# A change to a kernel

A Trainium2 kernel in raw Bass. Each change is traced through the code before it is run; then its result is given, and at the end why.

## The inputs

From the reference program:

~~~python
kernel_name = 'mk_seq_preln_d1_jaxref_r8_a2981b'
_drawn_inputs = setup_inputs
def setup_inputs(seed: int=0):
    np.random.seed(seed)
    _w = jnp.asarray
    def _L0_attn_setup():
        import jax, jax.numpy as jnp
        import numpy as np
        D_K, D_MODEL, NUM_HEADS = (64, 128, 16)
        def _xavier(key, shape):
            fan_in, fan_out = (shape[-2], shape[-1])
            limit = float(np.sqrt(6.0 / (fan_in + fan_out)))
            return jax.random.uniform(key, shape, jnp.float32, -limit, limit)
        key = jax.random.key(seed)
        kx, kq, kk, kv, ko = jax.random.split(key, 5)
        x = jax.random.normal(kx, (2, 256, D_MODEL), dtype=jnp.float32)
        w_q = _xavier(kq, (NUM_HEADS, D_MODEL, D_K))
        w_k = _xavier(kk, (NUM_HEADS, D_MODEL, D_K))
        w_v = _xavier(kv, (NUM_HEADS, D_MODEL, D_K))
        w_o = _xavier(ko, (NUM_HEADS * D_K, D_MODEL))
        return {'x': x, 'w_q': w_q, 'w_k': w_k, 'w_v': w_v, 'w_o': w_o}
    _L0_attn_in = _L0_attn_setup()
    def _L0_ffn_setup():
        import math
        import jax, jax.numpy as jnp
        import numpy as np
        B, S, D, F, E = (8, 256, 128, 512, 8)
        CAPACITY_FACTOR = 1.0
        key = jax.random.key(seed)
        k1, k2, k3, k4 = jax.random.split(key, 4)
        x = jax.random.normal(k1, (B, S, D), dtype=jnp.float32)
        Wr = jax.random.normal(k2, (D, E), dtype=jnp.float32) * (1.0 / math.sqrt(D))
        W1 = jax.random.normal(k3, (E, D, F), dtype=jnp.float32) * (1.0 / math.sqrt(D))
        W2 = jax.random.normal(k4, (E, F, D), dtype=jnp.float32) * (1.0 / math.sqrt(F))
        return {'x': x, 'Wr': Wr, 'W1': W1, 'W2': W2}
    _L0_ffn_in = _L0_ffn_setup()
    _d = {'L0_attn_x': _L0_attn_in['x'], 'L0_attn_w_q': _L0_attn_in['w_q'], 'L0_attn_w_k': _L0_attn_in['w_k'], 'L0_attn_w_v': _L0_attn_in['w_v'], 'L0_attn_w_o': _L0_attn_in['w_o'], 'L0_ffn_Wr': _L0_ffn_in['Wr'], 'L0_ffn_W1': _L0_ffn_in['W1'], 'L0_ffn_W2': _L0_ffn_in['W2']}
    _x0 = _d['L0_attn_x']
    _d['L0_attn_x'] = jax.random.normal(jax.random.fold_in(jax.random.key(seed), 1), (4, 1024, 128), dtype=_x0.dtype)
    del _x0
    return _d
def setup_inputs(seed=0):
    import zlib
    import numpy as np
    out = dict(_drawn_inputs(seed))
    spreads = {}
    factors = {}
    for name, (base, spread) in spreads.items():
        noise = np.random.default_rng([zlib.crc32(name.encode()), seed]).standard_normal(out[name].shape)
        drawn = base * np.exp(spread * noise) if base else spread * noise
        out[name] = jnp.asarray(drawn.astype(out[name].dtype))
    for name, factor in factors.items():
        out[name] = (out[name] * factor).astype(out[name].dtype)
    return out
~~~

## The kernel

This version passes the check below. Parts that the changes do not touch are left out, as marked.

~~~python
from contextlib import ExitStack
import concourse.bass as bass
from concourse import mybir
F32 = mybir.dt.float32
F32R = mybir.dt.float32r
I32 = mybir.dt.int32
U32 = mybir.dt.uint32
BF16 = mybir.dt.bfloat16
ALU = mybir.AluOpType
ACT = mybir.ActivationFunctionType
AX_X = mybir.AxisListType.X
P = 128
HALF = 512
EPS = 1e-5
QK_AT = {0: 0, 1: 1, 3: 2, 5: 3}
V_AT = {7: 0, 8: 1}
SUM_AT = {10: 0, 12: 1}
WO_AT = {17: 0, 21: 1}
C_AT = {23: 0, 29: 1}
RECIP_AT = {11 + n: divmod(n, 4) for n in range(8)}
MAX_AT = {4: 1, 5: 1, 6: 1, 7: 2, 8: 2, 9: 2, 10: 1, **{u: 1 for u in range(11, 19)},
          19: 2, 20: 1, 21: 2, 22: 1, 23: 2, 24: 1, 25: 2, 26: 1, 27: 2}
UNITS = 32
def max_units(u):
    first = sum(n for v, n in MAX_AT.items() if v < u)
    return range(first, first + MAX_AT.get(u, 0))
def block_kernel(nc, x_in, w_q, w_k, w_v, w_o, w_r, w_1, w_2, out):
    B, S, D = x_in.shape
    H, _, DK = w_q.shape
    E, _, F = w_1.shape
    T = B * S
    TT = T // P
    QT = S // P
    KT = S // P
    PAIRS = B * H // 2
    HP = H // 2
    CAP = -(-T // E)
    FC = F // P
    ST = CAP // P
    SCALE = 1.0 / float(DK) ** 0.5
    NB = 8
    KB = DK + NB
    RING = 4
    assert D == P and 2 * DK == P and 2 * HALF == S and QT == NB and CAP == HALF and PAIRS % 2 == 0
    assert sum(MAX_AT.values()) == UNITS == 4 * KT
    x_t = x_in.rearrange("b (n p) d -> b p n d", p=P)
    out_t = out.rearrange("b (n p) d -> b p n d", p=P)
    wq_d = w_q.rearrange("h d k -> d h k")
# ... lines 49 to 51 left out
    slots_d = nc.dram_tensor("tokens_by_slot", (E * CAP + T, D), F32, kind="Internal").ap()
    made_d = nc.dram_tensor("outputs_by_slot", (E * CAP, D), F32, kind="Internal").ap()
    with ExitStack() as ctx:
        def sb(name, shape, dt=F32):
            return ctx.enter_context(nc.sbuf_tensor(name, shape, dt))
        def sem(name):
            return ctx.enter_context(nc.semaphore(name))
# ... lines 59 to 73 left out
        with ExitStack() as later:
            def sb_later(name, shape):
                return later.enter_context(nc.sbuf_tensor(name, shape, F32))
# ... lines 77 to 82 left out
        kA = [[sb(f"kA{i}{p}", [P, S], F32R) for p in range(2)] for i in range(2)]
        qA = [[sb(f"qA{i}{p}", [P, S], F32R) for p in range(2)] for i in range(2)]
        kB = [[sb(f"kB{i}{p}", [KB, S], F32R) for p in range(2)] for i in range(2)]
        qB = [[sb(f"qB{i}{p}", [KB, S], F32R) for p in range(2)] for i in range(2)]
# ... lines 87 to 90 left out
        V = [sb(f"V{i}", [P, KT * P]) for i in range(2)]
# ... lines 92 to 99 left out
        def P_tile(kt, p, half):
            at = ((kt % RING) * 2 + p) * S + half * HALF
            return ring[:, at:at + HALF]
        ps_s = [ctx.enter_context(nc.psum_tensor(f"ps_s{i}", [P, HALF], F32)) for i in range(2)]
        ps_m = [ctx.enter_context(nc.psum_tensor(f"ps_m{i}", [P, HALF], F32)) for i in range(2)]
        ps_z = [ctx.enter_context(nc.psum_tensor(f"ps_z{i}", [P, HALF], F32)) for i in range(2)]
        ps_x = [ctx.enter_context(nc.psum_tensor(f"ps_x{i}", [P, HALF], F32)) for i in range(2)]
# ... lines 107 to 120 left out
        hT_ready = sem("hT_ready")
        qk_done = sem("qk_done")
        qk_cast = sem("qk_cast")
        qk_low = sem("qk_low")
        v_done = sem("v_done")
        v_copied = sem("v_copied")
        m_done = sem("m_done")
# ... lines 128 to 130 left out
        c_placed = sem("c_placed")
        scores_ready = sem("scores_ready")
        exp_done = sem("exp_done")
# ... lines 134 to 137 left out
        recip_done = sem("recip_done")
        z_ready = sem("z_ready")
        wo_done = sem("wo_done")
        wo_added = sem("wo_added")
# ... lines 142 to 164 left out
        def h_tok(b):
            return ring[:, b * S:(b + 1) * S]
        h2T = ring[:, T:2 * T]
        square = ring[:, T:T + S]
        yg = ring[:, T:2 * T]
        block = ctx.enter_context(nc.Block())
        PAIR_LOOP = (PAIRS - 2) // 2
        @block.sync
        def _(sp):
            for b in range(B):
                sp.dma_start(x2[:, b * S:(b + 1) * S].rearrange("p (n d) -> p n d", d=D),
                             x_t[b]).then_inc(x_loaded[b], 16)
            sp.dma_start(wr[:, :], w_r).then_inc(wr_loaded, 16)
            def load_weights(j, par):
                hp, b = j % HP, j // HP
                view = wst[par][:, 0:4 * DK].rearrange("p (h t k) -> p h t k", h=2, t=2)
                sp.wait_ge(hT_ready, 2 * b + 2)
                sp.dma_start(view[:, :, 0, :], wq_d[:, bass.ds(2 * hp, 2), :]).then_inc(w_loaded[par], 16)
                sp.dma_start(view[:, :, 1, :], wk_d[:, bass.ds(2 * hp, 2), :]).then_inc(w_loaded[par], 16)
                sp.dma_start(wst[par][:, 4 * DK:6 * DK].rearrange("p (h k) -> p h k", h=2),
                             wv_d[:, bass.ds(2 * hp, 2), :]).then_inc(w_loaded[par], 16)
                sp.dma_start(hTs[par][:, :], hT[:, bass.ds(b * S, S)]).then_inc(w_loaded[par], 16)
            def load_wo(j, par):
                sp.dma_start(wo[par][:, :].rearrange("p (o d) -> p o d", o=1),
                             wo_d[:, bass.ds(j % HP, 1), :]).then_inc(wo_loaded[par], 16)
            def loads(j, par):
                sp.wait_ge(v_done, 2 * j - 2)
                load_weights(j, par)
                sp.wait_ge(wo_done, 2 * j - 2)
                load_wo(j, par)
            for j in range(2):
                load_weights(j, j)
                load_wo(j, j)
            sp.wait_ge(dve_consts, 4)
            for n in range(E * CAP // S):
                sp.dma_start(slots_d[n * S:(n + 1) * S, :].rearrange("(p n) d -> p (n d)", p=P),
                             zeros[:, :]).then_inc(zeroed, 16)
            with sp.Fori(0, PAIR_LOOP) as i:
                for q in range(2):
                    loads(2 * i + 2 + q, q)
            sp.wait_ge(scores_ready, UNITS * PAIRS)
            sp.dma_start(w1_sb[:, :].rearrange("p (e f) -> p e f", e=E),
                         w_1.rearrange("e d f -> d e f")).then_inc(w1_loaded, 16)
            for c in range(FC):
                sp.dma_start(w2_sb[:, c * E * D:(c + 1) * E * D].rearrange("p (e d) -> p e d", e=E),
                             w_2.rearrange("e (c p) d -> c p e d", p=P)[c]).then_inc(w2_loaded, 16)
            def store_made(e):
                sp.wait_ge(ye_copied, e + 1)
                sp.dma_start(made_d[e * CAP:(e + 1) * CAP, :].rearrange("(n p) d -> p n d", p=P),
                             ye[e % 2][:, :].rearrange("p (n d) -> p n d", d=D)).then_inc(ye_stored[e % 2], 16)
            sp.wait_ge(scattered, 16 * TT)
            for e in range(E):
                if e >= 2:
                    sp.wait_ge(xe_turned, e - 1)
                sp.dma_start(xe[e % 2][:, :].rearrange("p (n d) -> p n d", d=D),
                             slots_d[e * CAP:(e + 1) * CAP, :].rearrange("(n p) d -> p n d", p=P)
                             ).then_inc(xe_loaded[e % 2], 16)
                if e >= 2:
                    store_made(e - 2)
            store_made(E - 2)
            store_made(E - 1)
            for b in range(B):
                sp.wait_ge(out_ready, QT * (b + 1))
                sp.dma_start(out_t[b], x2[:, b * S:(b + 1) * S].rearrange("p (n d) -> p n d", d=D)
                             ).then_inc(stored, 16)
            sp.wait_ge(stored, 16 * B)
        @block.gpsimd
        def _(pool):
            pool.wait_ge(dve_consts, 3)
            pool.affine_select(out=ident[:, :], in_=ident[:, :], compare_op=ALU.is_equal, fill=0.0,
                               base=0, pattern=[[-1, P]], channel_multiplier=1).then_inc(consts, 1)
            pool.affine_select(out=rowmask[:, :].rearrange("p (t q) -> p t q", q=P),
                               in_=rowmask[:, :].rearrange("p (t q) -> p t q", q=P),
                               compare_op=ALU.is_equal, fill=0.0, base=-DK,
                               pattern=[[-1, NB], [0, P]], channel_multiplier=1).then_inc(consts, 1)
            pool.affine_select(out=upper[:, :], in_=upper[:, :], compare_op=ALU.is_gt, fill=0.0,
                               base=0, pattern=[[1, P]], channel_multiplier=-1).then_inc(consts, 1)
            pool.iota(token_no[:, :], pattern=[[P, TT]], base=0, channel_multiplier=1,
                      allow_small_or_imprecise_dtypes=True).then_inc(consts, 1)
            pool.iota(iota_e, pattern=[[0, TT], [1, E]], base=0, channel_multiplier=0,
                      allow_small_or_imprecise_dtypes=True).then_inc(consts, 1)
            for b in range(B):
                pool.wait_ge(h_ready, b + 1)
                pool.tensor_tensor(x2[:, b * S:(b + 1) * S], x2[:, b * S:(b + 1) * S], h_tok(b),
                                   ALU.add).then_inc(residual_ready, 1)
            def add_up(j, par):
                for kt in range(1, KT):
                    for p in range(2):
                        a = acc[par][:, p * S:(p + 1) * S]
                        n = 2 * (kt - 1) + p
                        pool.wait_ge(exp_done, UNITS * j + 4 * kt + 3 + p)
                        if kt > 1:
                            pool.wait_ge(summed, 14 * j + n - 1)
                        before = a if kt > 1 else ring[:, p * S:(p + 1) * S]
                        now = ring[:, ((kt % RING) * 2 + p) * S:((kt % RING) * 2 + p + 1) * S]
                        pool.tensor_tensor(a, before, now, ALU.add).then_inc(summed, 1)
            add_up(0, 0)
            with pool.Fori(0, PAIR_LOOP) as i:
                for q in range(2):
                    add_up(2 * i + 1 + q, (1 + q) % 2)
            add_up(PAIRS - 1, (PAIRS - 1) % 2)
            pool.wait_ge(index_ready, 1)
            pool.wait_ge(zeroed, 16 * (E * CAP // S))
            for t in range(TT):
                pool.indirect_dma_start(
                    out=slots_d, out_offset=bass.IndirectOffsetOnAxis(ap=scatter_at[:, t:t + 1].bitcast(U32), axis=0),
                    in_=ring[:, t * D:(t + 1) * D], in_offset=None,
                ).then_inc(scattered, 16)
            for n in range(2):
                pool.wait_ge(ye_stored[n], 16 * (E // 2))
            pool.wait_ge(logits_done, 1)
            for t in range(TT):
                pool.indirect_dma_start(
                    out=yg[:, t * D:(t + 1) * D], out_offset=None, in_=made_d,
                    in_offset=bass.IndirectOffsetOnAxis(ap=gather_at[:, t:t + 1].bitcast(U32), axis=0),
                ).then_inc(gathered, 16)
        @block.scalar
        def _(act):
            def squares_and_root(n):
                act.wait_ge(centred, n + 1)
                act.activation(square, h_tok(n % B), ACT.Square).then_inc(squared, 1)
                act.wait_ge(var_ready, n + 1)
                act.activation(stats[:, 3 * QT:4 * QT], stats[:, 2 * QT:3 * QT], ACT.Sqrt).then_inc(root_ready, 1)
            def copy_turned(n, into, done, turned):
                act.wait_ge(turned, n + 1)
                act.activation(into[:, n * HALF:(n + 1) * HALF], ps_x[n % 2][:, :], ACT.Copy).then_inc(done, 1)
            for b in range(B):
                squares_and_root(b)
                copy_turned(2 * b, hT, hT_ready, h_turned)
                copy_turned(2 * b + 1, hT, hT_ready, h_turned)
            def cast_qk(j, par, use):
                p, half = divmod(use, 2)
                c = slice(half * HALF, (half + 1) * HALF)
                b = ps_x[use % 2]
                act.wait_ge(qk_done, 4 * j + use + 1)
                act.activation(qA[par][p][0:DK, c], b[0:DK, :], ACT.Copy)
                act.activation(kA[par][p][DK:P, c], b[DK:P, :], ACT.Copy)
                act.activation(qA[par][p][DK:P, c], b[0:DK, :], ACT.Copy)
                act.activation(kB[par][p][0:DK, c], b[DK:P, :], ACT.Copy).then_inc(qk_cast, 1)
            def copy_v(j, par, half):
                act.wait_ge(v_done, 2 * j + half + 1)
                act.activation(V[par][:, half * HALF:(half + 1) * HALF], ps_x[half][:, :],
                               ACT.Copy).then_inc(v_copied, 1)
            def copy_z(j, half):
                act.wait_ge(pv_done, 2 * KT * (j + 1) - 1 + half)
                act.activation(zr[:, half * HALF:(half + 1) * HALF], ps_z[half][:, :], ACT.Copy).then_inc(z_copied, 1)
            def unit(j, u, first):
                kt, half, p = u // 4, (u // 2) % 2, u % 2
                if not (first and kt < RING):
                    was = kt - RING if kt >= RING else kt - RING + KT
                    back = j if kt >= RING else j - 1
                    if p == 0:
                        act.wait_ge(pv_done, 2 * KT * back + 2 * was + half + 1)
                    if half == 0:
                        act.wait_ge(summed, 14 * back + 2 * (max(was, 1) - 1) + p + 1)
                act.wait_ge(scores_ready, UNITS * j + u + 1)
                act.activation(P_tile(kt, p, half), ps_s[u % 2][:, :], ACT.Exp, scale=SCALE).then_inc(exp_done, 1)
            def pair(j, par, first=False, last=False):
                for u in range(UNITS):
                    unit(j, u, first)
                    if not last and u in QK_AT:
                        cast_qk(j + 1, 1 - par, QK_AT[u])
                    if not last and u in V_AT:
                        copy_v(j + 1, 1 - par, V_AT[u])
                    if not first and u in (2, 4):
                        copy_z(j - 1, u // 2 - 1)
            for use in range(4):
                cast_qk(0, 0, use)
            for half in range(2):
                copy_v(0, 0, half)
            act.wait_ge(residual_ready, B)
            pair(0, 0, first=True)
            with act.Fori(0, PAIR_LOOP) as i:
                for q in range(2):
                    pair(2 * i + 1 + q, (1 + q) % 2)
            pair(PAIRS - 1, (PAIRS - 1) % 2, last=True)
            for half in range(2):
                copy_z(PAIRS - 1, half)
            for b in range(B):
                squares_and_root(B + b)
            for n in range(2 * B):
                copy_turned(n, h2T, h2T_ready, h2_turned)
            act.wait_ge(shifted, 1)
            act.activation(ex, ex, ACT.Exp).then_inc(route_exp, 1)
            def copy_made(e):
                act.wait_ge(down_done, e + 1)
                if e >= 2:
                    act.wait_ge(ye_stored[e % 2], 16 * (e // 2))
                act.activation(ye[e % 2][:, :], ps_z[e % 2][:, :], ACT.Copy).then_inc(ye_copied, 1)
# ... lines 354 to 362 left out
        def _(dve):
# ... lines 364 to 374 left out
            def then(ins):
                steps[0] += 1
                ins.then_inc(chain, 1)
                dve.wait_ge(chain, steps[0])
            def stat(k):
                return stats[:, k * QT:(k + 1) * QT]
            def norm(n, b):
                x3 = x2[:, b * S:(b + 1) * S].rearrange("p (t d) -> p t d", d=D)
                h3 = h_tok(b).rearrange("p (t d) -> p t d", d=D)
                def wide(a):
                    return a.rearrange("p (t o) -> p t o", o=1).to_broadcast([P, QT, D])
                then(dve.tensor_reduce(stat(0), x3, AX_X, ALU.add))
                then(dve.tensor_scalar(stat(1), stat(0), 1.0 / D, None, ALU.mult))
                dve.tensor_tensor(h3, x3, wide(stat(1)), ALU.subtract).then_inc(centred, 1)
                dve.wait_ge(squared, n + 1)
                then(dve.tensor_reduce(stat(0), square.rearrange("p (t d) -> p t d", d=D), AX_X, ALU.add))
                dve.tensor_scalar(stat(2), stat(0), 1.0 / D, EPS, ALU.mult, ALU.add).then_inc(var_ready, 1)
                dve.wait_ge(root_ready, n + 1)
                then(dve.reciprocal(stat(4), stat(3)))
                then(dve.tensor_tensor(stat(5), stat(4), stat(4), ALU.mult))
                then(dve.tensor_tensor(stat(6), stat(5), stat(2), ALU.mult))
                then(dve.tensor_scalar(stat(5), stat(6), -0.5, 1.5, ALU.mult, ALU.add))
                then(dve.tensor_tensor(stat(7), stat(5), stat(4), ALU.mult))
                dve.tensor_tensor(h3, h3, wide(stat(7)), ALU.mult).then_inc(h_ready, 1)
            for b in range(B):
                dve.wait_ge(x_loaded[b], 16)
                norm(b, b)
            def low_qk(j, par, use):
                p, half = divmod(use, 2)
                c = slice(half * HALF, (half + 1) * HALF)
                b = ps_x[use % 2]
                dve.wait_ge(qk_cast, 4 * j + use + 1)
                dve.tensor_tensor(qB[par][p][0:DK, c], b[0:DK, :], qA[par][p][0:DK, c].bitcast(F32), ALU.subtract)
                dve.tensor_tensor(kA[par][p][0:DK, c], b[DK:P, :], kA[par][p][DK:P, c].bitcast(F32),
                                  ALU.subtract).then_inc(qk_low, 1)
            def reduce_max(j, m):
                p, qt, kh = m // 16, (m // 2) % 8, m % 2
                dve.wait_ge(m_done, UNITS * j + m + 1)
                dve.tensor_reduce(mxp[p][:, qt, kh:kh + 1], ps_m[m % 2][:, :], AX_X, ALU.max).then_inc(maxed, 1)
                if m % 16 == 15:
                    dve.wait_ge(maxed, UNITS * j + m + 1)
                    dve.tensor_reduce(mxw[p][:, DK:KB], mxp[p][:, :, :], AX_X, ALU.max).then_inc(mx_ready, 1)
            def place_max(j, par, p):
                dve.wait_ge(c_done, 2 * j + p + 1)
                rows = ps_x[p][DK:KB, 0:P].rearrange("r (o q) -> r o q", o=1).to_broadcast([NB, QT, P])
                dve.tensor_tensor(qB[par][p][DK:KB, :].rearrange("r (t q) -> r t q", q=P), rows,
                                  rowmask[DK:KB, :].rearrange("r (t q) -> r t q", q=P), ALU.mult).then_inc(c_placed, 1)
            def recip(j, half, quarter):
                c = half * HALF + quarter * P
                if quarter == 0:
                    dve.wait_ge(sums_done, 2 * j + half + 1)
                dve.reciprocal(rc[:, c:c + P], ps_x[half][:, quarter * P:(quarter + 1) * P]).then_inc(recip_done, 1)
                if quarter == 3:
                    dve.wait_ge(recip_done, 8 * j + 4 * half + 4)
                    dve.wait_ge(z_copied, 2 * j + half + 1)
                    d = slice(half * HALF, (half + 1) * HALF)
                    dve.tensor_tensor(zT[:, d], zr[:, d], rc[:, d], ALU.mult).then_inc(z_ready, 1)
            def add_wo(j, g):
                dve.wait_ge(wo_done, 2 * j + g + 1)
                at = x2[:, bass.ds((j // HP) * S + g * HALF, HALF)]
                dve.tensor_tensor(at, ps_x[g][:, :], at, ALU.add).then_inc(wo_added, 1)
            def pair(j, par, first=False, last=False):
                for u in range(UNITS):
                    if not last:
                        for m in max_units(u):
                            reduce_max(j + 1, m)
                        if u in QK_AT:
                            low_qk(j + 1, 1 - par, QK_AT[u])
                    if not first:
                        if u in RECIP_AT:
                            recip(j - 1, *RECIP_AT[u])
                        if u in WO_AT:
                            add_wo(j - 1, WO_AT[u])
                    if not last and u in C_AT:
                        place_max(j + 1, 1 - par, C_AT[u])
            for use in range(4):
                low_qk(0, 0, use)
            for m in range(UNITS):
                reduce_max(0, m)
            for p in range(2):
                place_max(0, 0, p)
            dve.wait_ge(residual_ready, B)
            pair(0, 0, first=True)
            with dve.Fori(0, PAIR_LOOP) as i:
                for q in range(2):
                    pair(2 * i + 1 + q, (1 + q) % 2)
            pair(PAIRS - 1, (PAIRS - 1) % 2, last=True)
            for n in range(8):
                recip(PAIRS - 1, *divmod(n, 4))
            for g in range(2):
                add_wo(PAIRS - 1, g)
            dve.wait_ge(wo_added, 2 * PAIRS)
            for b in range(B):
                norm(B + b, b)
            def wide(a):
                return a.rearrange("p (t o) -> p t o", o=1).to_broadcast([P, TT, E])
# ... lines 471 to 512 left out
        def _(pe):
            pe.wait_ge(consts, 5)
            pe.wait_ge(dve_consts, 12)
            for b in range(B):
                pe.wait_ge(h_ready, b + 1)
                for g in range(2):
                    n = 2 * b + g
                    if n >= 2:
                        pe.wait_ge(hT_ready, n - 1)
                    for i in range(4):
                        t = 4 * g + i
                        mm = pe.transpose(ps_x[g][:, i * P:(i + 1) * P], h_tok(b)[:, t * D:(t + 1) * D], ident[:, :])
                    mm.then_inc(h_turned, 1)
            def project_qk(j, par, use, bank_free):
                p, half = divmod(use, 2)
                if use == 0:
                    pe.wait_ge(w_loaded[par], 64 * (j // 2) + 64)
                bank_free()
                pe.matmul(ps_x[use % 2][:, :], wst[par][:, p * P:(p + 1) * P],
                          hTs[par][:, half * HALF:(half + 1) * HALF], start=True, stop=True).then_inc(qk_done, 1)
            def project_v(j, par, half):
                pe.wait_ge(qk_low, 4 * j + 3 + half)
                for i in range(4):
                    t = 4 * half + i
                    mm = pe.matmul(ps_x[half][:, i * P:(i + 1) * P], hTs[par][:, t * P:(t + 1) * P],
                                   wst[par][:, 4 * DK:6 * DK], start=True, stop=True)
                mm.then_inc(v_done, 1)
            def max_scores(j, par, m):
                p, qt, kh = m // 16, (m // 2) % 8, m % 2
                pe.wait_ge(qk_low, 4 * j + 2 * p + 2)
                if not (isinstance(j, int) and j == 0 and m < 2):
                    pe.wait_ge(maxed, UNITS * j + m - 1)
                pe.matmul(ps_m[m % 2][:, :], qA[par][p][:, qt * P:(qt + 1) * P],
                          kA[par][p][:, kh * HALF:(kh + 1) * HALF], start=True, stop=True).then_inc(m_done, 1)
            def turn_max(j, p, bank_free):
                pe.wait_ge(mx_ready, 2 * j + p + 1)
                bank_free()
                pe.transpose(ps_x[p][0:KB, 0:P], mxw[p][:, :], ident[:, :]).then_inc(c_done, 1)
            def scores(j, par, u):
                kt, half, p = u // 4, (u // 2) % 2, u % 2
                if u < 2:
                    pe.wait_ge(c_placed, 2 * j + u + 1)
                if not (isinstance(j, int) and j == 0 and u < 2):
                    pe.wait_ge(exp_done, UNITS * j + u - 1)
                c = slice(half * HALF, (half + 1) * HALF)
                k = slice(kt * P, (kt + 1) * P)
                pe.matmul(ps_s[u % 2][:, :], kA[par][p][:, k], qA[par][p][:, c], start=True, stop=False)
                pe.matmul(ps_s[u % 2][:, :], kB[par][p][:, k], qB[par][p][:, c], start=False,
                          stop=True).then_inc(scores_ready, 1)
            def values(j, par, kt, half, first=False):
                if kt == 0:
                    pe.wait_ge(v_copied, 2 * j + 2)
                    if not first:
                        pe.wait_ge(z_copied, 2 * j - 1 + half)
                pe.wait_ge(exp_done, UNITS * j + 4 * kt + 2 * half + 2)
                for p in range(2):
                    mm = pe.matmul(ps_z[half][p * DK:(p + 1) * DK, :],
                                   V[par][:, kt * P + p * DK:kt * P + (p + 1) * DK], P_tile(kt, p, half),
                                   start=(kt == 0), stop=(kt == KT - 1))
                mm.then_inc(pv_done, 1)
            def softmax_sums(j, par, half, bank_free):
                pe.wait_ge(summed, 14 * j + 14)
                bank_free()
                for p in range(2):
                    at = p * S + half * HALF
                    mm = pe.matmul(ps_x[half][p * DK:(p + 1) * DK, :], ones[:, :], acc[par][:, at:at + HALF],
                                   start=True, stop=True)
                mm.then_inc(sums_done, 1)
            def project_out(j, par, g):
                pe.wait_ge(wo_loaded[par], 16 * (j // 2) + 16)
                pe.wait_ge(z_ready, 2 * j + g + 1)
                for i in range(4):
                    t = 4 * g + i
                    mm = pe.matmul(ps_x[g][:, i * P:(i + 1) * P], zT[:, t * P:(t + 1) * P], wo[par][:, :],
                                   start=True, stop=True)
                mm.then_inc(wo_done, 1)
            def pair(j, par, first=False, last=False):
                nxt = 1 - par
                for u in range(UNITS):
                    kt, odd = u // 4, u % 4
                    scores(j, par, u)
                    ms = list(max_units(u)) if not last else []
                    for m in ms[:1]:
                        max_scores(j + 1, nxt, m)
                    if odd in (1, 3) and (kt > 0 or not first):
                        half = odd // 2
                        if kt > 0:
                            values(j, par, kt - 1, half, first)
                        else:
                            values(j - 1, nxt, KT - 1, half)
                    if not last and u in QK_AT:
                        use = QK_AT[u]
                        def free():
                            if use < 2:
                                pe.wait_ge(c_placed, 2 * j + use + 1)
                            else:
                                pe.wait_ge(qk_low, 4 * (j + 1) + use - 1)
                        project_qk(j + 1, nxt, use, free)
                    if not last and u in V_AT:
                        project_v(j + 1, nxt, V_AT[u])
                    if not first and u in SUM_AT:
                        half = SUM_AT[u]
                        if last:
                            softmax_sums(j - 1, nxt, half, lambda: pe.wait_ge(c_placed, 2 * j + half + 1))
                        else:
                            softmax_sums(j - 1, nxt, half, lambda: pe.wait_ge(v_copied, 2 * (j + 1) + half + 1))
                    if not first and u in WO_AT:
                        project_out(j - 1, nxt, WO_AT[u])
                    if not last and u in C_AT:
                        p = C_AT[u]
                        if first:
                            turn_max(j + 1, p, lambda: pe.wait_ge(v_copied, 2 * (j + 1) + p + 1))
                        else:
                            turn_max(j + 1, p, lambda: pe.wait_ge(wo_added, 2 * (j - 1) + p + 1))
                    for m in ms[1:]:
                        max_scores(j + 1, nxt, m)
            for use in range(4):
                project_qk(0, 0, use, (lambda: pe.wait_ge(hT_ready, 2 * B)) if use < 2
                           else (lambda: pe.wait_ge(qk_low, use - 1)))
            for half in range(2):
                project_v(0, 0, half)
            for m in range(UNITS):
                max_scores(0, 0, m)
            for p in range(2):
                turn_max(0, p, lambda: pe.wait_ge(v_copied, p + 1))
            pair(0, 0, first=True)
            with pe.Fori(0, PAIR_LOOP) as i:
                for q in range(2):
                    pair(2 * i + 1 + q, (1 + q) % 2)
            last = PAIRS - 1
            pair(last, last % 2, last=True)
            for half in range(2):
                values(last, last % 2, KT - 1, half)
            for half in range(2):
                softmax_sums(last, last % 2, half, lambda: pe.wait_ge(wo_added, 2 * last - 1 + half))
            for g in range(2):
                project_out(last, last % 2, g)
            pe.wait_ge(wo_added, 2 * PAIRS)
            for n in range(2 * B):
                pe.wait_ge(h_ready, B + n // 2 + 1)
# ... lines 653 to 706 left out
_INS = ["L0_attn_x", "L0_attn_w_q", "L0_attn_w_k", "L0_attn_w_v", "L0_attn_w_o", "L0_ffn_Wr", "L0_ffn_W1", "L0_ffn_W2"]
def kernel(**inputs):
# ... lines 709 to 714 left out
    for name in _INS:
        a = _np.ascontiguousarray(inputs[name])
        arrays[f"in_{name}"] = a
        args.append(nc.dram_tensor(f"in_{name}", a.shape, _mybir.dt.from_np(a.dtype), kind="ExternalInput").ap())
    shape = inputs["L0_attn_x"].shape
    args.append(nc.dram_tensor("out_0", shape, _mybir.dt.float32, kind="ExternalOutput").ap())
# ... lines 721 to 724 left out
~~~

## The check

Each version is built for the chip and then run in the instruction-level simulator with its race detector on. The run must end, and the outputs must be finite and agree with the reference within bounds. A version can fail by a data race, a semaphore race, a deadlock, NaN or inf, wrong values, a read of memory that it has not written, or a refusal by the build. The simulator fills memory that was never written with NaN and refuses most reads of bytes that still belong to an earlier tile.

## Change 1, to the kernel above

~~~diff
--- before.py
+++ after.py
@@ -12,18 +12,20 @@
 P = 128
 HALF = 512
 EPS = 1e-5
-QK_AT = {0: 0, 1: 1, 3: 2, 5: 3}
-V_AT = {7: 0, 8: 1}
-SUM_AT = {10: 0, 12: 1}
-WO_AT = {17: 0, 21: 1}
-C_AT = {23: 0, 29: 1}
-RECIP_AT = {11 + n: divmod(n, 4) for n in range(8)}
-MAX_AT = {4: 1, 5: 1, 6: 1, 7: 2, 8: 2, 9: 2, 10: 1, **{u: 1 for u in range(11, 19)},
-          19: 2, 20: 1, 21: 2, 22: 1, 23: 2, 24: 1, 25: 2, 26: 1, 27: 2}
+QK_AT = {0: 0, 1: 1, 4: 2, 6: 3}
+V_AT = {8: 0, 9: 1}
+C_AT = {17: 0, 25: 1}
+SUM_AT = {24: 0, 28: 1}
+RECIP_AT = {25: (0, 0), 26: (0, 1), 27: (0, 2), 28: (0, 3), 29: (1, 0), 30: (1, 1), 31: (1, 2), 32: (1, 3)}
+WO_AT = {14: 0, 19: 1}
+MAX_FROM, MAX_TO = 4, 25
 UNITS = 32
+LOW_Q, LOW_K = 1, 2
+Z_AT = {3: 0, 4: 1}
 def max_units(u):
-    first = sum(n for v, n in MAX_AT.items() if v < u)
-    return range(first, first + MAX_AT.get(u, 0))
+    def before(v):
+        return UNITS * min(max(v - MAX_FROM, 0), MAX_TO - MAX_FROM) // (MAX_TO - MAX_FROM)
+    return range(before(u), before(u + 1))
 def block_kernel(nc, x_in, w_q, w_k, w_v, w_o, w_r, w_1, w_2, out):
     B, S, D = x_in.shape
     H, _, DK = w_q.shape
@@ -42,7 +44,7 @@
     KB = DK + NB
     RING = 4
     assert D == P and 2 * DK == P and 2 * HALF == S and QT == NB and CAP == HALF and PAIRS % 2 == 0
-    assert sum(MAX_AT.values()) == UNITS == 4 * KT
+    assert UNITS == 4 * KT
     x_t = x_in.rearrange("b (n p) d -> b p n d", p=P)
     out_t = out.rearrange("b (n p) d -> b p n d", p=P)
     wq_d = w_q.rearrange("h d k -> d h k")
@@ -121,6 +123,7 @@
         hT_ready = sem("hT_ready")
         qk_done = sem("qk_done")
         qk_cast = sem("qk_cast")
+        qk_cast_again = sem("qk_cast_again")
         qk_low = sem("qk_low")
         v_done = sem("v_done")
         v_copied = sem("v_copied")
@@ -168,7 +171,7 @@
         square = ring[:, T:T + S]
         yg = ring[:, T:2 * T]
         block = ctx.enter_context(nc.Block())
-        PAIR_LOOP = (PAIRS - 2) // 2
+        PAIR_LOOP = (PAIRS - 4) // 2
         @block.sync
         def _(sp):
             for b in range(B):
@@ -187,11 +190,6 @@
             def load_wo(j, par):
                 sp.dma_start(wo[par][:, :].rearrange("p (o d) -> p o d", o=1),
                              wo_d[:, bass.ds(j % HP, 1), :]).then_inc(wo_loaded[par], 16)
-            def loads(j, par):
-                sp.wait_ge(v_done, 2 * j - 2)
-                load_weights(j, par)
-                sp.wait_ge(wo_done, 2 * j - 2)
-                load_wo(j, par)
             for j in range(2):
                 load_weights(j, j)
                 load_wo(j, j)
@@ -199,9 +197,19 @@
             for n in range(E * CAP // S):
                 sp.dma_start(slots_d[n * S:(n + 1) * S, :].rearrange("(p n) d -> p (n d)", p=P),
                              zeros[:, :]).then_inc(zeroed, 16)
+            def loads(j, par):
+                sp.wait_ge(v_done, 2 * j - 2)
+                load_weights(j, par)
+                sp.wait_ge(wo_done, 2 * j - 4)
+                load_wo(j - 1, 1 - par)
+            sp.wait_ge(v_done, 2)
+            load_weights(2, 0)
             with sp.Fori(0, PAIR_LOOP) as i:
                 for q in range(2):
-                    loads(2 * i + 2 + q, q)
+                    loads(2 * i + 3 + q, (1 + q) % 2)
+            loads(PAIRS - 1, (PAIRS - 1) % 2)
+            sp.wait_ge(wo_done, 2 * PAIRS - 4)
+            load_wo(PAIRS - 1, (PAIRS - 1) % 2)
             sp.wait_ge(scores_ready, UNITS * PAIRS)
             sp.dma_start(w1_sb[:, :].rearrange("p (e f) -> p e f", e=E),
                          w_1.rearrange("e d f -> d e f")).then_inc(w1_loaded, 16)
@@ -258,11 +266,9 @@
                         before = a if kt > 1 else ring[:, p * S:(p + 1) * S]
                         now = ring[:, ((kt % RING) * 2 + p) * S:((kt % RING) * 2 + p + 1) * S]
                         pool.tensor_tensor(a, before, now, ALU.add).then_inc(summed, 1)
-            add_up(0, 0)
-            with pool.Fori(0, PAIR_LOOP) as i:
-                for q in range(2):
-                    add_up(2 * i + 1 + q, (1 + q) % 2)
-            add_up(PAIRS - 1, (PAIRS - 1) % 2)
+            with pool.Fori(0, PAIRS // 2) as i:
+                for par in range(2):
+                    add_up(2 * i + par, par)
             pool.wait_ge(index_ready, 1)
             pool.wait_ge(zeroed, 16 * (E * CAP // S))
             for t in range(TT):
@@ -292,21 +298,25 @@
                 squares_and_root(b)
                 copy_turned(2 * b, hT, hT_ready, h_turned)
                 copy_turned(2 * b + 1, hT, hT_ready, h_turned)
-            def cast_qk(j, par, use):
+            def cast_qk(j, par, use, again):
                 p, half = divmod(use, 2)
                 c = slice(half * HALF, (half + 1) * HALF)
                 b = ps_x[use % 2]
                 act.wait_ge(qk_done, 4 * j + use + 1)
-                act.activation(qA[par][p][0:DK, c], b[0:DK, :], ACT.Copy)
-                act.activation(kA[par][p][DK:P, c], b[DK:P, :], ACT.Copy)
-                act.activation(qA[par][p][DK:P, c], b[0:DK, :], ACT.Copy)
-                act.activation(kB[par][p][0:DK, c], b[DK:P, :], ACT.Copy).then_inc(qk_cast, 1)
+                if not again:
+                    act.activation(qA[par][p][0:DK, c], b[0:DK, :], ACT.Copy)
+                    act.activation(kA[par][p][DK:P, c], b[DK:P, :], ACT.Copy).then_inc(qk_cast, 1)
+                else:
+                    act.activation(qA[par][p][DK:P, c], b[0:DK, :], ACT.Copy)
+                    act.activation(kB[par][p][0:DK, c], b[DK:P, :], ACT.Copy).then_inc(qk_cast_again, 1)
             def copy_v(j, par, half):
                 act.wait_ge(v_done, 2 * j + half + 1)
                 act.activation(V[par][:, half * HALF:(half + 1) * HALF], ps_x[half][:, :],
                                ACT.Copy).then_inc(v_copied, 1)
-            def copy_z(j, half):
+            def copy_z(j, half, first=False):
                 act.wait_ge(pv_done, 2 * KT * (j + 1) - 1 + half)
+                if not first:
+                    act.wait_ge(z_ready, 2 * j - 1 + half)
                 act.activation(zr[:, half * HALF:(half + 1) * HALF], ps_z[half][:, :], ACT.Copy).then_inc(z_copied, 1)
             def unit(j, u, first):
                 kt, half, p = u // 4, (u // 2) % 2, u % 2
@@ -319,24 +329,28 @@
                         act.wait_ge(summed, 14 * back + 2 * (max(was, 1) - 1) + p + 1)
                 act.wait_ge(scores_ready, UNITS * j + u + 1)
                 act.activation(P_tile(kt, p, half), ps_s[u % 2][:, :], ACT.Exp, scale=SCALE).then_inc(exp_done, 1)
-            def pair(j, par, first=False, last=False):
+            def pair(j, par, first=False, second=False, last=False):
                 for u in range(UNITS):
                     unit(j, u, first)
-                    if not last and u in QK_AT:
-                        cast_qk(j + 1, 1 - par, QK_AT[u])
+                    for again in range(2):
+                        if not last and u - again in QK_AT:
+                            cast_qk(j + 1, 1 - par, QK_AT[u - again], again)
                     if not last and u in V_AT:
                         copy_v(j + 1, 1 - par, V_AT[u])
-                    if not first and u in (2, 4):
-                        copy_z(j - 1, u // 2 - 1)
+                    if not first and u in Z_AT:
+                        copy_z(j - 1, Z_AT[u], first=second)
             for use in range(4):
-                cast_qk(0, 0, use)
+                cast_qk(0, 0, use, False)
+                cast_qk(0, 0, use, True)
             for half in range(2):
                 copy_v(0, 0, half)
             act.wait_ge(residual_ready, B)
             pair(0, 0, first=True)
+            pair(1, 1, second=True)
             with act.Fori(0, PAIR_LOOP) as i:
-                for q in range(2):
-                    pair(2 * i + 1 + q, (1 + q) % 2)
+                for par in range(2):
+                    pair(2 * i + 2 + par, par)
+            pair(PAIRS - 2, 0)
             pair(PAIRS - 1, (PAIRS - 1) % 2, last=True)
             for half in range(2):
                 copy_z(PAIRS - 1, half)
@@ -399,14 +413,16 @@
             for b in range(B):
                 dve.wait_ge(x_loaded[b], 16)
                 norm(b, b)
-            def low_qk(j, par, use):
+            def low_qk(j, par, use, of_q):
                 p, half = divmod(use, 2)
                 c = slice(half * HALF, (half + 1) * HALF)
                 b = ps_x[use % 2]
-                dve.wait_ge(qk_cast, 4 * j + use + 1)
-                dve.tensor_tensor(qB[par][p][0:DK, c], b[0:DK, :], qA[par][p][0:DK, c].bitcast(F32), ALU.subtract)
-                dve.tensor_tensor(kA[par][p][0:DK, c], b[DK:P, :], kA[par][p][DK:P, c].bitcast(F32),
-                                  ALU.subtract).then_inc(qk_low, 1)
+                if of_q:
+                    dve.wait_ge(qk_cast, 4 * j + use + 1)
+                    dve.tensor_tensor(qB[par][p][0:DK, c], b[0:DK, :], qA[par][p][0:DK, c].bitcast(F32), ALU.subtract)
+                else:
+                    dve.tensor_tensor(kA[par][p][0:DK, c], b[DK:P, :], kA[par][p][DK:P, c].bitcast(F32),
+                                      ALU.subtract).then_inc(qk_low, 1)
             def reduce_max(j, m):
                 p, qt, kh = m // 16, (m // 2) % 8, m % 2
                 dve.wait_ge(m_done, UNITS * j + m + 1)
@@ -433,32 +449,38 @@
                 dve.wait_ge(wo_done, 2 * j + g + 1)
                 at = x2[:, bass.ds((j // HP) * S + g * HALF, HALF)]
                 dve.tensor_tensor(at, ps_x[g][:, :], at, ALU.add).then_inc(wo_added, 1)
-            def pair(j, par, first=False, last=False):
-                for u in range(UNITS):
+            def pair(j, par, first=False, second=False, last=False):
+                for u in range(UNITS + 1):
+                    if not last and u - 1 in C_AT:
+                        place_max(j + 1, 1 - par, C_AT[u - 1])
                     if not last:
                         for m in max_units(u):
                             reduce_max(j + 1, m)
-                        if u in QK_AT:
-                            low_qk(j + 1, 1 - par, QK_AT[u])
-                    if not first:
-                        if u in RECIP_AT:
-                            recip(j - 1, *RECIP_AT[u])
-                        if u in WO_AT:
-                            add_wo(j - 1, WO_AT[u])
-                    if not last and u in C_AT:
-                        place_max(j + 1, 1 - par, C_AT[u])
+                        if u - LOW_Q in QK_AT:
+                            low_qk(j + 1, 1 - par, QK_AT[u - LOW_Q], True)
+                        if u - LOW_K in QK_AT:
+                            low_qk(j + 1, 1 - par, QK_AT[u - LOW_K], False)
+                    if not (first or second) and u - 1 in WO_AT:
+                        add_wo(j - 2, WO_AT[u - 1])
+                    if not first and u in RECIP_AT:
+                        recip(j - 1, *RECIP_AT[u])
             for use in range(4):
-                low_qk(0, 0, use)
+                low_qk(0, 0, use, True)
+                low_qk(0, 0, use, False)
             for m in range(UNITS):
                 reduce_max(0, m)
             for p in range(2):
                 place_max(0, 0, p)
             dve.wait_ge(residual_ready, B)
             pair(0, 0, first=True)
+            pair(1, 1, second=True)
             with dve.Fori(0, PAIR_LOOP) as i:
-                for q in range(2):
-                    pair(2 * i + 1 + q, (1 + q) % 2)
-            pair(PAIRS - 1, (PAIRS - 1) % 2, last=True)
+                for par in range(2):
+                    pair(2 * i + 2 + par, par)
+            pair(PAIRS - 2, 0)
+            pair(PAIRS - 1, 1, last=True)
+            for g in range(2):
+                add_wo(PAIRS - 2, g)
             for n in range(8):
                 recip(PAIRS - 1, *divmod(n, 4))
             for g in range(2):
@@ -523,15 +545,17 @@
                         t = 4 * g + i
                         mm = pe.transpose(ps_x[g][:, i * P:(i + 1) * P], h_tok(b)[:, t * D:(t + 1) * D], ident[:, :])
                     mm.then_inc(h_turned, 1)
-            def project_qk(j, par, use, bank_free):
+            def qk_out(j, use):
+                pe.wait_ge(qk_low, 4 * j + use + 1)
+                pe.wait_ge(qk_cast_again, 4 * j + use + 1)
+            def project_qk(j, par, use):
                 p, half = divmod(use, 2)
                 if use == 0:
                     pe.wait_ge(w_loaded[par], 64 * (j // 2) + 64)
-                bank_free()
                 pe.matmul(ps_x[use % 2][:, :], wst[par][:, p * P:(p + 1) * P],
                           hTs[par][:, half * HALF:(half + 1) * HALF], start=True, stop=True).then_inc(qk_done, 1)
             def project_v(j, par, half):
-                pe.wait_ge(qk_low, 4 * j + 3 + half)
+                qk_out(j, 2 + half)
                 for i in range(4):
                     t = 4 * half + i
                     mm = pe.matmul(ps_x[half][:, i * P:(i + 1) * P], hTs[par][:, t * P:(t + 1) * P],
@@ -539,14 +563,14 @@
                 mm.then_inc(v_done, 1)
             def max_scores(j, par, m):
                 p, qt, kh = m // 16, (m // 2) % 8, m % 2
-                pe.wait_ge(qk_low, 4 * j + 2 * p + 2)
+                if m % 16 == 0:
+                    qk_out(j, 2 * p + 1)
                 if not (isinstance(j, int) and j == 0 and m < 2):
                     pe.wait_ge(maxed, UNITS * j + m - 1)
                 pe.matmul(ps_m[m % 2][:, :], qA[par][p][:, qt * P:(qt + 1) * P],
                           kA[par][p][:, kh * HALF:(kh + 1) * HALF], start=True, stop=True).then_inc(m_done, 1)
-            def turn_max(j, p, bank_free):
+            def turn_max(j, p):
                 pe.wait_ge(mx_ready, 2 * j + p + 1)
-                bank_free()
                 pe.transpose(ps_x[p][0:KB, 0:P], mxw[p][:, :], ident[:, :]).then_inc(c_done, 1)
             def scores(j, par, u):
                 kt, half, p = u // 4, (u // 2) % 2, u % 2
@@ -564,15 +588,13 @@
                     pe.wait_ge(v_copied, 2 * j + 2)
                     if not first:
                         pe.wait_ge(z_copied, 2 * j - 1 + half)
-                pe.wait_ge(exp_done, UNITS * j + 4 * kt + 2 * half + 2)
                 for p in range(2):
                     mm = pe.matmul(ps_z[half][p * DK:(p + 1) * DK, :],
                                    V[par][:, kt * P + p * DK:kt * P + (p + 1) * DK], P_tile(kt, p, half),
                                    start=(kt == 0), stop=(kt == KT - 1))
                 mm.then_inc(pv_done, 1)
-            def softmax_sums(j, par, half, bank_free):
+            def softmax_sums(j, par, half):
                 pe.wait_ge(summed, 14 * j + 14)
-                bank_free()
                 for p in range(2):
                     at = p * S + half * HALF
                     mm = pe.matmul(ps_x[half][p * DK:(p + 1) * DK, :], ones[:, :], acc[par][:, at:at + HALF],
@@ -586,7 +608,7 @@
                     mm = pe.matmul(ps_x[g][:, i * P:(i + 1) * P], zT[:, t * P:(t + 1) * P], wo[par][:, :],
                                    start=True, stop=True)
                 mm.then_inc(wo_done, 1)
-            def pair(j, par, first=False, last=False):
+            def pair(j, par, first=False, second=False, last=False):
                 nxt = 1 - par
                 for u in range(UNITS):
                     kt, odd = u // 4, u % 4
@@ -599,54 +621,72 @@
                         if kt > 0:
                             values(j, par, kt - 1, half, first)
                         else:
-                            values(j - 1, nxt, KT - 1, half)
+                            values(j - 1, nxt, KT - 1, half, second)
                     if not last and u in QK_AT:
                         use = QK_AT[u]
-                        def free():
-                            if use < 2:
-                                pe.wait_ge(c_placed, 2 * j + use + 1)
-                            else:
-                                pe.wait_ge(qk_low, 4 * (j + 1) + use - 1)
-                        project_qk(j + 1, nxt, use, free)
+                        if use >= 2:
+                            qk_out(j + 1, use - 2)
+                        elif first or second:
+                            pe.wait_ge(c_placed, 2 * j + use + 1)
+                        else:
+                            pe.wait_ge(recip_done, 8 * (j - 2) + 4 * use + 4)
+                        project_qk(j + 1, nxt, use)
                     if not last and u in V_AT:
                         project_v(j + 1, nxt, V_AT[u])
+                    if not (first or second) and u in WO_AT:
+                        if last:
+                            pe.wait_ge(recip_done, 8 * (j - 2) + 4 * WO_AT[u] + 4)
+                        else:
+                            pe.wait_ge(v_copied, 2 * (j + 1) + WO_AT[u] + 1)
+                        project_out(j - 2, par, WO_AT[u])
+                    if not last and u in C_AT:
+                        p = C_AT[u]
+                        if first or second:
+                            pe.wait_ge(v_copied, 2 * (j + 1) + p + 1)
+                        else:
+                            pe.wait_ge(wo_added, 2 * (j - 2) + p + 1)
+                        turn_max(j + 1, p)
                     if not first and u in SUM_AT:
                         half = SUM_AT[u]
                         if last:
-                            softmax_sums(j - 1, nxt, half, lambda: pe.wait_ge(c_placed, 2 * j + half + 1))
+                            pe.wait_ge(wo_added, 2 * (j - 2) + half + 1)
                         else:
-                            softmax_sums(j - 1, nxt, half, lambda: pe.wait_ge(v_copied, 2 * (j + 1) + half + 1))
-                    if not first and u in WO_AT:
-                        project_out(j - 1, nxt, WO_AT[u])
-                    if not last and u in C_AT:
-                        p = C_AT[u]
-                        if first:
-                            turn_max(j + 1, p, lambda: pe.wait_ge(v_copied, 2 * (j + 1) + p + 1))
-                        else:
-                            turn_max(j + 1, p, lambda: pe.wait_ge(wo_added, 2 * (j - 1) + p + 1))
+                            pe.wait_ge(c_placed, 2 * (j + 1) + half + 1)
+                        softmax_sums(j - 1, nxt, half)
                     for m in ms[1:]:
                         max_scores(j + 1, nxt, m)
             for use in range(4):
-                project_qk(0, 0, use, (lambda: pe.wait_ge(hT_ready, 2 * B)) if use < 2
-                           else (lambda: pe.wait_ge(qk_low, use - 1)))
+                if use < 2:
+                    pe.wait_ge(hT_ready, 2 * B)
+                else:
+                    qk_out(0, use - 2)
+                project_qk(0, 0, use)
             for half in range(2):
                 project_v(0, 0, half)
             for m in range(UNITS):
                 max_scores(0, 0, m)
             for p in range(2):
-                turn_max(0, p, lambda: pe.wait_ge(v_copied, p + 1))
+                pe.wait_ge(v_copied, p + 1)
+                turn_max(0, p)
             pair(0, 0, first=True)
+            pair(1, 1, second=True)
             with pe.Fori(0, PAIR_LOOP) as i:
-                for q in range(2):
-                    pair(2 * i + 1 + q, (1 + q) % 2)
+                for par in range(2):
+                    pair(2 * i + 2 + par, par)
+            pair(PAIRS - 2, 0)
             last = PAIRS - 1
-            pair(last, last % 2, last=True)
+            pair(last, 1, last=True)
+            pe.wait_ge(exp_done, UNITS * PAIRS)
             for half in range(2):
-                values(last, last % 2, KT - 1, half)
+                values(last, 1, KT - 1, half)
+            for g in range(2):
+                pe.wait_ge(recip_done, 8 * (last - 1) + 4 * g + 4)
+                project_out(last - 1, 0, g)
             for half in range(2):
-                softmax_sums(last, last % 2, half, lambda: pe.wait_ge(wo_added, 2 * last - 1 + half))
+                pe.wait_ge(wo_added, 2 * (last - 1) + half + 1)
+                softmax_sums(last, 1, half)
             for g in range(2):
-                project_out(last, last % 2, g)
+                project_out(last, 1, g)
             pe.wait_ge(wo_added, 2 * PAIRS)
             for n in range(2 * B):
                 pe.wait_ge(h_ready, B + n // 2 + 1)
~~~

### Trace

1. Hunks in order.
- Schedule tables for `ps_x` uses, new `max_units`, `Z_AT`, `LOW_Q`, `LOW_K`.
- One new semaphore, `qk_cast_again`.
- `PAIR_LOOP` becomes `(PAIRS - 4) // 2`.
- SP: `load_wo` runs one pair later than the weights.
- Pool: all pairs in one loop.
- ACT: `cast_qk` split in two; `copy_z` gains a `z_ready` wait.
- DVE: `low_qk` split, 33 steps, `add_wo` two pairs late, recips at 25..32.
- PE: `qk_out`, rewritten bank waits, `exp_done` wait removed from `values`, a new tail.

2. Counts. B=4, H=16, so PAIRS=32 and PAIR_LOOP=14. Pairs run 0, 1, loop 2..29, 30, 31 on PE, ACT and DVE. Pool runs 2i+par for i 0..15, which is 0..31. `before(4)`=0, `before(5)`=1, `before(6)`=3, `before(25)`=32. All 32 maxima are issued; m=15 falls at u=14, m=16 at u=15, m=31 at u=24. `max_units(32)` is empty.

3. Is bank `ps_x[0]` always free before a PE write? Steady pair j: use 0 at u=0 waits `recip_done >= 8(j-2)+4`, the sums of j-2 read in DVE pair j-1, u=28. Use 2 at u=4 calls `qk_out(j+1,0)`. V0 at u=8 calls `qk_out(j+1,2)`. WO at u=14 waits `v_copied`. C at u=17 waits `wo_added >= 2(j-2)+1`. SUM at u=24 waits `c_placed >= 2(j+1)+1`. Each names the preceding reader.

4. Bank `ps_x[1]`: use 1 (u=1) waits recip 8(j-2)+8, from DVE step 32. Use 3 (u=6) waits qk_out(.,1), V1 (u=9) qk_out(.,3), WO (u=19) v_copied, C (u=25) wo_added +2, SUM (u=28) c_placed +2. Chain complete. Pairs 0 and 1 have no WO, and C waits `v_copied`. Pair 1's use 0 waits `c_placed >= 3`, the placement made in pair 0; pair 2 waits `recip_done >= 4`, the sums of pair 0. Pair 31 has no qk, V or C: WO waits recip of 29, SUM waits wo_added of 29.

5. Removed wait: `pe.wait_ge(exp_done, UNITS * j + 4 * kt + 2 * half + 2)`. For half 0 of kt-1 the need is 32j+4kt-2; `scores` at u=4kt+1 has just waited 32j+4kt. For half 1 the need is 32j+4kt and u=4kt+3 waited 32j+4kt+2. For kt=7 of the old pair the needs are 32j-2 and 32j, against waits of 32j and 32j+2. The tail has its own wait for 1024. Redundant, so no stale P read.

6. Does `low_qk(..., False)` lack its wait? It reads `kA[par][p][DK:P, c]` with no wait. The Q part of the same use runs one step earlier (u=1,2,5,7 against 2,3,6,8) and waits `qk_cast >= 4j+use+1`, raised by the kA cast itself. DVE already holds that value.

7. Do readers of the late copies wait? `qA[DK:P]` is read by `max_scores`; m=0 and m=16 call `qk_out(j, 2p+1)`, covering both halves of p. Other m follow on PE. `kB` is read by `scores` next pair; `project_v` half 1 has waited qk_out(.,3), and c_placed covers the qB rows.

8. Does splitting the casts put two readers on one bank? ACT raises `qk_cast` after two copies. DVE then reads `b[0:DK, :]` of `ps_x[use % 2]` while ACT's second half reads the same bank, having waited only for `qk_done`. Nothing orders these two. Both only read PSUM, and their SBUF targets are disjoint: ACT writes qA[DK:P] and kB, DVE writes qB[0:DK] and kA[0:DK]. No byte is written by one and touched by the other. The Trainium skill's PSUM page says that a ScalarE read and a VectorE read of one bank and quadrant in the same cycle do collide on silicon. Whether the check's detector counts read against read is not shown. This stays open as the main risk.

9. `zr`: DVE reads z of j-1 in pair j at steps 28 and 32. ACT rewrites it with `copy_z(j)` in pair j+1 at u=3,4. The wait `z_ready >= 2j-1+half` is exactly the multiply of j-1. Pair 1 skips it because zr is fresh. The pv_done targets 16(j+1)-1 and 16(j+1) come from PE u=1 and u=3. PE's `values(.,0,half)` at u=5,7 then waits z_copied. No cycle: DVE pair j step 32 needs only PE pair j u=28.

10. `zT`: z of j-1 overwrites z of j-2 at DVE steps 28 and 32 of pair j. `add_wo(j-2,g)` at steps 15 and 20 has waited `wo_done`, so PE's reads at u=14,19 are finished. In the tail `add_wo(30,g)` comes before the recips of 31.

11. `V[nxt]` is rewritten at ACT u=8,9; `copy_z` at u=4 waited pv_done 16j, covering its last reader. `acc[nxt]` is read at u=24,28 of pair j; Pool's next write needs `exp_done` 32(j+1)+7, which follows `scores_ready` raised behind those matmuls, and matmuls complete in order on TensorE.

12. SP. `load_weights(2,0)` waits v_done 2. `loads(3,1)`: v_done 4, then wo_done 2, then wo(2) into slot 0, whose reader project_out(0) gives wo_done 2. The loop runs j=3..30, then 31; wo(31) waits wo_done 60, project_out(29). Does the queue stall PE? `loads(j)` ends at project_out(j-3), PE pair j-1 u=19; weights j+1 are needed in pair j. It advances. Wo(j-1) is needed in pair j+1. Counts `16*(j//2)+16` match two slots.

13. Deadlock within a pair. PE u=4 m=0 needs DVE u=3 and ACT u=2. V1 at u=9 needs DVE step 8, which needs only PE maxima of u=8. DVE step 18 waits c_done from PE u=17, which needs DVE 14 and 15. PE u=25 needs DVE 24 and 20. DVE 29 needs PE u=28, which needs DVE 26. Every dependence points backwards.

14. Tail: project_out(30) waits recip of 30, sums(31) wait wo_added 61 and 62, project_out(31) waits z_ready 63 and 64, behind recips and copy_z(31). Its z_ready wait 61+half is raised in DVE pair 31. `wo[0]` is now read after scores_ready 1024, when w1 loads. The allocation of `wo` and of the later buffers is left out, so it cannot be placed; `wo[1]` was already read there before.

15. Weighing. Buffers, counters and progress all close. The riskiest new access is the shared read of `ps_x` by ACT and DVE after the early `qk_cast`. PE's rewrite is closed by `qk_out`, which waits on both sides, and the pair itself is read against read, which a data-race rule normally admits. The forecast is a pass, with a bank-conflict report as the alternative.

Verdict before the run: it passes the check (chance of passing: 69 in 100).

### Result

The version failed with a data race.

~~~text
PsumBankConflict: PSUM bank conflict (core 0): DVE READ(ps_x0) and the earlier Activation READ(ps_x0) both use PSUM bank 6, partitions 0-31, and nothing orders them: the earlier instruction is Activation instruction #19 and engine DVE is only synchronized with Activation instructions through #18.
Prior Instruction I-683 : ACT Activation wait:S[qk_done]>=1 out=[dt.float32r@qA00_set+65536:[[1024, 64], [1, 512]]] in=[dt.float32@ps_x0_set:[[512, 64], [1, 512]], 0, 1, 0] func=ActivationFunctionType.Copy 
Current Instruction I-1948 : DVE TensorTensor wait:S[qk_cast]>=1 out=[dt.float32r@qB00_set:[[1024, 64], [1, 512]]] in=[dt.float32@ps_x0_set:[[512, 64], [1, 512]], dt.float32@qA00_set:[[1024, 64], [1, 512]]] op=AluOpType.subtract 
~~~

## Trying a fix

Step 8 found it. Activation #19 is the later `qA[DK:P]` cast; DVE I-1948 waits only `qk_cast>=1`, known through #18, and both read bank 6, partitions 0-31. Repair: give each cast stage one half of the bank, and make DVE's K part wait for `qk_cast_again`.

~~~diff
--- before.py
+++ after.py
@@ -306,7 +306,7 @@
                 if not again:
                     act.activation(qA[par][p][0:DK, c], b[0:DK, :], ACT.Copy)
-                    act.activation(kA[par][p][DK:P, c], b[DK:P, :], ACT.Copy).then_inc(qk_cast, 1)
+                    act.activation(qA[par][p][DK:P, c], b[0:DK, :], ACT.Copy).then_inc(qk_cast, 1)
                 else:
-                    act.activation(qA[par][p][DK:P, c], b[0:DK, :], ACT.Copy)
+                    act.activation(kA[par][p][DK:P, c], b[DK:P, :], ACT.Copy)
                     act.activation(kB[par][p][0:DK, c], b[DK:P, :], ACT.Copy).then_inc(qk_cast_again, 1)
             def copy_v(j, par, half):
@@ -422,4 +422,5 @@
                     dve.tensor_tensor(qB[par][p][0:DK, c], b[0:DK, :], qA[par][p][0:DK, c].bitcast(F32), ALU.subtract)
                 else:
+                    dve.wait_ge(qk_cast_again, 4 * j + use + 1)
                     dve.tensor_tensor(kA[par][p][0:DK, c], b[DK:P, :], kA[par][p][DK:P, c].bitcast(F32),
                                       ALU.subtract).then_inc(qk_low, 1)
~~~

Both casts from partitions 0-63 now precede DVE's Q read, and both from 64-127 precede its K read. ACT's later stage may overlap the Q read only in other quadrants. The new wait at DVE step u+2 needs ACT unit u+1, so it closes no cycle, and `qk_out` still covers every cast. The risks are a check coarser than quadrants or a fault hidden behind this first one; a pass is likelier. Chance of passing: 85 in 100.

The patched version passed the check.

The pass confirms that `ps_x` reads split by partition half and ordered per half satisfy the check; the patched version was not run on a chip. The patch cures the fault and keeps both split stages. ACT's later stage may still overlap DVE's Q read in other quadrants, but no longer the K read of the same use, which now waits for it. The message names only the Q read. By the printed code the K read had the same fault with the `kB` copy, since both read partitions 64-127 and the K read waited for nothing later than `qk_cast`. The second hunk orders that pair. Neither hunk was tested alone.

## Why change 1 failed

Two engines on one PSUM bank and quadrant must be ordered, reads included. The rule comes from the message and from the Trainium skill's PSUM page; disjoint SBUF outputs do not help. In the version before the change, `qk_cast` rose only after all four copies, and DVE waited for it before either subtraction.

A chip would be exposed too: the page measured ScalarE-read with VectorE-read raising `PSUM_COLLISION` and mostly returning wrong data when the accesses overlap in time. This kernel on a chip: not run.

The trace in hindsight. Step 8 found the exact pair, said "Nothing orders these two", and cited the page on colliding reads. It then left the matter open, and step 15 discounted it: "the pair itself is read against read, which a data-race rule normally admits". That rule was assumed. The printed failure list names a data race and does not say whether a bank conflict between two reads counts as one, but the PSUM page includes reads against reads and says to guard by bank × quadrant, not by address. That made a failure the better forecast before the run. Step 8 also spelled out only the Q read. The K read `b[DK:P, :]` against the `kB` copy was a second unordered pair on the same bank.

Step 8's test that "No byte is written by one and touched by the other" answers an ordinary data race, not a bank conflict. Its quadrant wording also points to the patched version's cure: reads left unordered may share a bank if they keep to different quadrants. Steps 3 and 4 traced only PE's rewrites of the banks; they say nothing about two readers of one filling. Step 5's arithmetic for the removed `exp_done` wait recounts correctly.

To carry over. When a semaphore increment is moved ahead of some of an engine's PSUM reads, check every remaining access of that bank against the other engine it releases. ScalarE and VectorE must be ordered per bank and quadrant even when both only read.
